# A change to a kernel

A Trainium2 kernel in Tile for eight cores. Each change is traced through the code before it is run; then its result is given, and at the end why.

## The inputs

From the reference program:

~~~python
kernel_name = 'mk_xattn_ffn_d1_seqx_r8_38d9ca'
~~~

The reference program's inputs, by name, type and shape, before any split over the cores:

~~~text
x: bfloat16 [8, 256, 256]
ctx_2048: bfloat16 [8, 1601, 256]
L0_xattn_W_fc: bfloat16 [256, 256]
L0_xattn_b_fc: bfloat16 [256]
L0_xattn_W_q: bfloat16 [256, 256]
L0_xattn_b_q: bfloat16 [256]
L0_xattn_W_k: bfloat16 [256, 256]
L0_xattn_b_k: bfloat16 [256]
L0_xattn_W_v: bfloat16 [256, 256, 1, 1]
L0_xattn_b_v: bfloat16 [256]
L0_ffn_gate_w: bfloat16 [256, 8]
L0_ffn_base_gate_up: bfloat16 [256, 1024]
L0_ffn_base_down: bfloat16 [512, 256]
L0_ffn_expert_gate_up: bfloat16 [8, 256, 1024]
L0_ffn_expert_down: bfloat16 [8, 512, 256]
~~~

## The kernel

This version passes the check below.

~~~python
import concourse.tile as tile
from concourse import bass, mybir
from concourse.masks import make_identity
F32 = mybir.dt.float32
BF = mybir.dt.bfloat16
FH = mybir.dt.float16
I32 = mybir.dt.int32
ACT = mybir.ActivationFunctionType
OP = mybir.AluOpType
AX = mybir.AxisListType
P = 128
NK = 1601
NT = 13
NP = NT * P
CH = [(0, 3), (3, 7), (7, 11), (11, 13)]
NSUB = 384
H = 16
DG = 16
E = 8
MARGIN = 65.0
FLAGS = 2 * H * P
CORES = ("core_a", "core_b", "hbm")
def input_shard_spec():
    return {"x": (CORES, None, None), "ctx_2048": (CORES, None, None)}
def ktile(j):
    return (j * P, min(P, NK - j * P))
class Kern:
    def __init__(self, tc, ins, outs):
        self.tc, self.nc, self.ins, self.out = tc, tc.nc, ins, outs[0]
    def bank(self, shape, dt):
        return self.ps["m"].tile(shape, dt, name="m")
    def warm(self, n):
        nc = self.nc
        ps = self.bank([P, 512], F32)
        for _ in range(n):
            nc.tensor.matmul(ps[:], lhsT=self.z[:, 0:P], rhs=self.z[:], start=True, stop=True)
    def load(self):
        nc, ins, sb = self.nc, self.ins, self.const
        x, ctx = ins["x"], ins["ctx_2048"]
        row = lambda n: ins[n][:].rearrange("(o f) -> o f", o=1)
        def rows(n, eng, part=1):
            t = sb.tile([part, 256], BF, name=n)
            eng.dma_start(out=t[:], in_=row(n) if part == 1 else row(n).broadcast_to([part, 256]))
            return t
        def wt(n):
            w = sb.tile([P, 2, 256], BF, name=n)
            src = ins["L0_xattn_" + n]
            nc.sync.dma_start_transpose(out=w[:], in_=src[:, :, 0, 0] if n == "W_v" else src[:, :])
            return w
        self.x = sb.tile([P, 2, 256], BF, name="x_sb")
        nc.scalar.dma_start(out=self.x[:], in_=x[0].rearrange("(t p) f -> p t f", p=P))
        self.bfr = rows("L0_xattn_b_fc", nc.gpsimd)
        self.bkr = rows("L0_xattn_b_k", nc.scalar)
        self.bqr = rows("L0_xattn_b_q", nc.scalar)
        self.cT = [sb.tile([P, 2, 512], BF, name=f"cT{a}") for a in range(4)]
        def cload(a):
            j0, j1 = CH[a]
            n = min(j1 * P, NK - 1) - j0 * P
            nc.sync.dma_start_transpose(out=self.cT[a][:, :, 0:n], in_=ctx[0, j0 * P : j0 * P + n, :])
        self.wfT = wt("W_fc")
        cload(0)
        self.wk0 = wt("W_k")
        cload(1)
        self.wq0 = wt("W_q")
        cload(2)
        cload(3)
        self.wvT = wt("W_v")
        last = NK - 1 - CH[3][0] * P
        with nc.allow_non_contiguous_dma(reason="one key row"):
            nc.scalar.dma_start(out=self.cT[3][:, :, last], in_=ctx[0, NK - 1, :].rearrange("(c p) -> p c", p=P))
        self.bfb = sb.tile([P, 256], BF, name="bfb")
        nc.sync.dma_start(out=self.bfb[:], in_=row("L0_xattn_b_fc").broadcast_to([P, 256]))
        self.bvb = rows("L0_xattn_b_v", nc.sync, P)
        self.gw = sb.tile([64, 4, E], BF, name="gw")
        nc.sync.dma_start(out=self.gw[:], in_=ins["L0_ffn_gate_w"][:, :].rearrange("(c p) e -> p c e", p=64))
        self.wgu, self.wd = [], []
        for e in range(E + 1):
            gu = ins["L0_ffn_base_gate_up"][:, :] if e == 0 else ins["L0_ffn_expert_gate_up"][e - 1]
            dn = ins["L0_ffn_base_down"][:, :] if e == 0 else ins["L0_ffn_expert_down"][e - 1]
            a = sb.tile([P, 4, 512], BF, name=f"wgu{e}")
            for half in range(2):
                nc.sync.dma_start(out=a[64 * half : 64 * half + 64], in_=gu[:, 512 * half : 512 * half + 512].rearrange("(c p) f -> p c f", p=64))
            b = sb.tile([P, 4, 256], BF, name=f"wd{e}")
            nc.sync.dma_start(out=b[:], in_=dn.rearrange("(c p) f -> p c f", p=P))
            self.wgu.append(a)
            self.wd.append(b)
    def consts(self):
        nc, sb = self.nc, self.const
        self.idb = sb.tile([P, P], BF, name="idb")
        make_identity(nc, self.idb[:])
        self.idh = sb.tile([P, P], FH, name="idh")
        nc.gpsimd.tensor_copy(out=self.idh[:], in_=self.idb[:])
        self.onec = sb.tile([P, 1], BF, name="onec")
        nc.gpsimd.memset(self.onec[:], 1.0)
        self.one = sb.tile([1, 1], BF, name="one")
        nc.vector.memset(self.one[:], 1.0)
        self.wqT = sb.tile([P, 2, H, 32], BF, name="wqT")
        self.wkT = sb.tile([P, 2, H, 32], BF, name="wkT")
        self.bpad = sb.tile([1, 2, H, 32], BF, name="bpad")
        nc.vector.memzero(self.bpad[:])
        nc.vector.memset(self.bpad[:, 0, :, 16:17], 1.0)
        self.pm = sb.tile([P, 2], F32, name="pm")
        nc.vector.memset(self.pm[:], 0.0)
        for j in range(4):
            nc.vector.memset(self.pm[32 * j : 32 * j + 32, j % 2 : j % 2 + 1], 0.25)
        nc.vector.memzero(self.wkT[:])
        nc.vector.memzero(self.wqT[:])
    def consts2(self):
        nc, sb = self.nc, self.const
        self.kT = [sb.tile([P, NP], FH, name=f"kT{g}") for g in range(4)]
        for g in range(4):
            nc.gpsimd.memset(self.kT[g][:, NK:NP], 0.0)
        self.Mp = sb.tile([P, 2, 4, 320], FH, name="Mp")
        nc.gpsimd.memzero(self.Mp[:])
        self.V = [sb.tile([P, H, 17], FH, name=f"V{j}") for j in range(NT)]
        nc.gpsimd.memset(self.V[NT - 1][:], 0.0)
        for j in range(NT):
            n = min(P, NK - j * P)
            nc.gpsimd.memset(self.V[j][:n, :, 16:17], 1.0)
    def pad(self, src, dst):
        self.nc.gpsimd.tensor_copy(out=dst[:].rearrange("p c h d -> p (c h) d")[:, :, 0:16], in_=src[:].rearrange("p c (h d) -> p (c h) d", d=16))
    def biasfc(self):
        nc, sb = self.nc, self.const
        self.bc = sb.tile([P, 10], F32, name="bc")
        ps = self.bank([P, 2], F32)
        for oc in range(2):
            nc.tensor.matmul(ps[:, oc : oc + 1], lhsT=self.bfr[:, oc * P : (oc + 1) * P], rhs=self.one[:], start=True, stop=True)
        nc.scalar.copy(self.bc[:, 8:10], ps[:])
    def biaskq(self):
        nc, sb = self.nc, self.const
        ps = self.bank([P, 8], F32)
        for k in range(2):
            for g in range(4):
                nc.tensor.matmul(ps[:, k * 4 + g : k * 4 + g + 1], lhsT=self.bpad[:, k, g * 4 : g * 4 + 4, :].rearrange("p h d -> p (h d)"), rhs=self.one[:], start=True, stop=True)
        nc.scalar.copy(self.bc[:, 0:8], ps[:])
        self.bq2 = sb.tile([P, 4], F32, name="bq2")
        nc.vector.tensor_scalar(out=self.bq2[:], in0=self.bc[:, 4:8], scalar1=self.pm[:, 1:2], scalar2=None, op0=OP.mult)
    def norm(self, srcs, outs, nm):
        nc, sb = self.nc, self.small
        n = range(len(srcs))
        mv = [sb.tile([P, 2], F32, name=f"{nm}{k}mv") for k in n]
        y = [sb.tile([P, 1], F32, name=f"{nm}{k}y") for k in n]
        t = [sb.tile([P, 1], F32, name=f"{nm}{k}t") for k in n]
        for k in n:
            nc.vector.bn_aggr(out=mv[k][:], in_=srcs[k])
        v = [mv[k][:, 1:2] for k in n]
        for k in n:
            nc.vector.tensor_scalar(out=v[k], in0=v[k], scalar1=1e-5, scalar2=256.0, op0=OP.add, op1=OP.mult)
        for k in n:
            nc.vector.tensor_scalar(out=y[k][:].bitcast(I32), in0=v[k].bitcast(I32), scalar1=-0.5, scalar2=1597463007.0, op0=OP.mult, op1=OP.add)
        for c in (3.0, 12.0):
            for k in n:
                nc.vector.scalar_tensor_tensor(out=t[k][:], in0=y[k][:], scalar=v[k], in1=y[k][:], op0=OP.mult, op1=OP.mult)
            for k in n:
                nc.vector.scalar_tensor_tensor(out=y[k][:], in0=t[k][:], scalar=c, in1=y[k][:], op0=OP.subtract, op1=OP.mult)
        for k in n:
            src, out = outs[k]
            nc.vector.tensor_scalar(out=out, in0=src, scalar1=mv[k][:, 0:1], scalar2=y[k][:, 0:1], op0=OP.subtract, op1=OP.mult)
    def norm1(self):
        nc = self.nc
        self.r = self.const.tile([P, 2, 256], FH, name="r")
        st = [self.small.tile([P, 6], F32, name=f"l1{t}st") for t in range(2)]
        for t in range(2):
            nc.vector.bn_stats(out=st[t][:], in_=self.x[:, t, :])
        self.norm([st[t][:] for t in range(2)], [(self.x[:, t, :], self.r[:, t, :]) for t in range(2)], "l1")
    def rtrans(self):
        nc = self.nc
        ps = self.bank([P, 2, 256], FH)
        for c in range(2):
            for t in range(2):
                nc.tensor.transpose(ps[:, c, t * P : (t + 1) * P], self.r[:, t, c * P : (c + 1) * P], self.idh[:])
        self.rT = self.const.tile([P, 2, 256], FH, name="rT")
        nc.vector.tensor_copy(out=self.rT[:], in_=ps[:])
    def refs(self):
        nc = self.nc
        self.refT = self.const.tile([P, 2, 256], FH, name="refT")
        for oc in range(2):
            ps = self.bank([P, 256], F32)
            for ic in range(2):
                nc.tensor.matmul(ps[:], lhsT=self.wfT[:, ic, oc * P : (oc + 1) * P], rhs=self.rT[:, ic, :], start=ic == 0, stop=ic == 1)
            self.relu("av"[oc], self.refT[:, oc, :], ps[:], oc)
    def relu(self, eng, out, in_, oc):
        nc = self.nc
        if eng == "a":
            nc.scalar.activation(out, in_, ACT.Relu, bias=self.bc[:, 8 + oc : 9 + oc])
        else:
            nc.vector.tensor_scalar(out=out, in0=in_, scalar1=self.bc[:, 8 + oc : 9 + oc], scalar2=0.0, op0=OP.add, op1=OP.max)
    def qgroup(self, g):
        nc = self.nc
        ps = self.bank([P, 256], F32)
        for c in range(2):
            nc.tensor.matmul(ps[:], lhsT=self.wqT[:, c, g * 4 : g * 4 + 4, :].rearrange("p h d -> p (h d)"), rhs=self.refT[:, c, :], start=c == 0, stop=c == 1)
        q = self.const.tile([P, 2, 2, P], FH, name=f"q0{g}")
        src = ps[:].rearrange("p (t q) -> p t q", t=2)
        nc.vector.tensor_scalar(out=q[:, :, 0, :], in0=src, scalar1=self.bc[:, 4 + g : 5 + g], scalar2=self.pm[:, 0:1], op0=OP.add, op1=OP.mult)
        nc.scalar.activation(q[:, :, 1, :], src, ACT.Identity, bias=self.bq2[:, g : g + 1], scale=self.pm[:, 1:2])
        self.q0.append(q)
    def residual(self, t):
        nc, sb = self.nc, self.const
        ps = self.bank([P, 256], F32)
        for c in range(2):
            nc.tensor.matmul(ps[:], lhsT=self.rT[:, c, t * P : (t + 1) * P], rhs=self.wfT[:, c, :], start=c == 0, stop=c == 1)
        xb = sb.tile([P, 256], F32, name=f"xb{t}")
        nc.gpsimd.tensor_add(out=xb[:], in0=self.x[:, t, :], in1=self.bvb[:])
        xr = sb.tile([P, 256], F32, name=f"xr{t}")
        nc.vector.tensor_add(out=xr[:], in0=ps[:], in1=self.bfb[:])
        nc.vector.scalar_tensor_tensor(out=xr[:], in0=xr[:], scalar=0.0, in1=xb[:], op0=OP.max, op1=OP.add)
        self.xr[t] = xr
    def sup(self, a, engs="av"):
        nc = self.nc
        j0, j1 = CH[a]
        n = min(j1 * P, NK) - j0 * P
        sT = self.const.tile([P, 2, 512], FH, name=f"supT{a}")
        ps = self.ps["aff"].tile([P, 2, 512], F32, name="aff")
        for oc in range(2):
            for ic in range(2):
                nc.tensor.matmul(ps[:, oc, :n], lhsT=self.wfT[:, ic, oc * P : (oc + 1) * P], rhs=self.cT[a][:, ic, :n], start=ic == 0, stop=ic == 1)
        for oc in range(2):
            self.relu(engs[oc], sT[:, oc, :n], ps[:, oc, :n], oc)
        self.supT.append(sT)
    def kgroup(self, a, g, act=False):
        nc = self.nc
        j0, j1 = CH[a]
        k0, n = j0 * P, min(j1 * P, NK) - j0 * P
        ps = self.bank([P, 512], F32)
        for c in range(2):
            nc.tensor.matmul(ps[:, :n], lhsT=self.wkT[:, c, g * 4 : g * 4 + 4, :].rearrange("p h d -> p (h d)"), rhs=self.supT[a][:, c, :n], start=c == 0, stop=c == 1)
        if act:
            nc.scalar.activation(self.kT[g][:, k0 : k0 + n], ps[:, :n], ACT.Identity, bias=self.bc[:, g : g + 1])
        else:
            nc.vector.tensor_scalar(out=self.kT[g][:, k0 : k0 + n], in0=ps[:, :n], scalar1=self.bc[:, g : g + 1], scalar2=None, op0=OP.add)
    def values(self, j):
        nc = self.nc
        ps = self.bank([P, 2, 256], F32)
        js = range(j, min(j + 2, NT))
        for jj in js:
            w = min(P, NK - jj * P)
            a = next(a for a in range(4) if CH[a][0] <= jj < CH[a][1])
            for c in range(2):
                nc.tensor.matmul(ps[:w, jj - j, :], lhsT=self.supT[a][:, c, (jj - CH[a][0]) * P : (jj - CH[a][0]) * P + w], rhs=self.wvT[:, c, :], start=c == 0, stop=c == 1)
        for jj in js:
            w = min(P, NK - jj * P)
            nc.vector.tensor_copy(out=self.V[jj][:w, :, 0:16], in_=ps[:w, jj - j, :].rearrange("p (h d) -> p h d", d=16))
    def maxima(self, t, g, b):
        nc = self.nc
        if b == 0:
            self.nm[t, g] = self.small.tile([P, 2, 2], F32, name="nm", bufs=4)
        nm = self.nm[t, g]
        pr = [self.bank([P, 512], F32) for r in range(2)]
        for r in range(2):
            s = slice(64 * r, 64 * r + 64)
            nc.tensor.matmul(pr[r][:, :NSUB], lhsT=self.q0[g][s, t, b, :], rhs=self.kT[g][s, :NSUB], start=True, stop=True)
        for r in range(2):
            nc.vector.tensor_reduce(out=nm[:, b, r : r + 1], in_=pr[r][:, :NSUB], axis=AX.X, op=OP.max, negate=True)
        if b == 1:
            self.setshift(t, g, MARGIN)
    def setshift(self, t, g, margin):
        self.nc.vector.tensor_scalar(out=self.Mp[:, t, g, :].rearrange("p (b x) -> p b x", b=2)[:, :, 16:128:64], in0=self.nm[t, g][:], scalar1=-margin, scalar2=None, op0=OP.add)
    def shift(self, t, g):
        nc = self.nc
        ps = self.bank([P, 2, P], FH)
        for b in range(2):
            nc.tensor.transpose(ps[:, b, :], self.Mp[:, t, g, b * P : (b + 1) * P], self.idh[:])
        qb = self.const.tile([P, 2, P], FH, name=f"qb{t}{g}")
        nc.vector.tensor_add(out=qb[:], in0=ps[:], in1=self.q0[g][:, t, :, :])
        self.qb[t, g] = qb
    def unit(self, t, g, j0):
        nc = self.nc
        if j0 == 0:
            self.pt[t, g] = self.work.tile([P, NT, 4, P], BF, name="pt", bufs=4)
        pt, qb = self.pt[t, g], self.qb[t, g]
        nj = min(2, NT - j0)
        ps = self.ps["aff"].tile([P, 2, 2, 256], F32, name="aff")
        for j in range(j0, j0 + nj):
            for r in range(2):
                s = slice(64 * r, 64 * r + 64)
                nc.tensor.matmul(ps[:, r, j - j0, :], lhsT=self.kT[g][s, j * P : (j + 1) * P], rhs=qb[s].rearrange("p b q -> p (b q)"), start=True, stop=True)
        nc.scalar.activation(pt[:, j0 : j0 + nj].rearrange("p k (r b) q -> p r k (b q)", r=2), ps[:, :, :nj, :], ACT.Exp)
    def weigh(self, t, g, part):
        nc = self.nc
        pt = self.pt[t, g]
        if part == 0:
            self.acc = [self.bank([P, 4, 17], F32) for r in range(2)]
        for j in range(0, 7) if part == 0 else range(7, NT):
            for h in range(4):
                for r in range(2):
                    s = slice(64 * r, 64 * r + 64)
                    nc.tensor.matmul(self.acc[r][:, h, :], lhsT=pt[s, j, h, :], rhs=self.V[j][s, g * 4 + h, :], start=(j == 0 and h == 0), stop=(j == NT - 1), skip_group_check=True)
    def attn(self, t, g):
        nc, acc = self.nc, self.acc
        rec = self.small.tile([P, 4], F32, name="rec", bufs=4)
        at = self.small.tile([P, 4, 17], F32, name="at", bufs=2)
        nc.vector.tensor_copy(out=at[:], in_=acc[0][:])
        nc.vector.tensor_add(out=at[:], in0=at[:], in1=acc[1][:])
        nc.gpsimd.tensor_copy(out=self.S[:, t, g * 4 : g * 4 + 4], in_=at[:, :, 16])
        nc.vector.reciprocal(out=rec[:], in_=at[:, :, 16])
        nc.vector.tensor_mul(out=at[:, :, 0:16], in0=at[:, :, 0:16], in1=rec[:].unsqueeze(2).to_broadcast([P, 4, 16]))
        nc.vector.tensor_add(out=self.x1[t][:, g * 64 : (g + 1) * 64].rearrange("p (h d) -> p h d", d=16), in0=at[:, :, 0:16], in1=self.xr[t][:, g * 64 : (g + 1) * 64].rearrange("p (h d) -> p h d", d=16))
        if g == 0:
            self.st[t] = self.small.tile([P, 4, 6], F32, name=f"l2{t}st")
        nc.vector.bn_stats(out=self.st[t][:, g, :], in_=self.x1[t][:, g * 64 : (g + 1) * 64])
    def norm2(self, t):
        nc = self.nc
        h = self.work.tile([P, 4, 2, 64], FH, name="h", bufs=2)
        self.norm([self.st[t][:]], [(self.x1[t][:].rearrange("p (c k) -> p c k", c=4).unsqueeze(2).to_broadcast([P, 4, 2, 64]), h[:])], f"l2{t}")
        self.h[t] = h
    def check(self):
        nc, sb = self.nc, self.small
        ok = sb.tile([P, 2 * H], F32, name="ok")
        ok2 = sb.tile([P, 2 * H], F32, name="ok2")
        cnt = sb.tile([P, 1], F32, name="cnt")
        cb = sb.tile([P, 1], BF, name="cb")
        s = self.S[:].rearrange("p t h -> p (t h)")
        nc.gpsimd.tensor_single_scalar(out=ok[:], in_=s, scalar=1e-30, op=OP.is_gt)
        nc.gpsimd.tensor_single_scalar(out=ok2[:], in_=s, scalar=1e33, op=OP.is_lt)
        nc.gpsimd.tensor_mul(out=ok[:], in0=ok[:], in1=ok2[:])
        nc.vector.tensor_reduce(out=cnt[:], in_=ok[:], axis=AX.X, op=OP.add)
        nc.gpsimd.tensor_copy(out=cb[:], in_=cnt[:])
        ps = self.bank([1, 1], F32)
        nc.tensor.matmul(ps[:], lhsT=cb[:], rhs=self.onec[:], start=True, stop=True)
        self.good = sb.tile([1, 1], I32, name="good")
        nc.vector.tensor_copy(out=self.good[:], in_=ps[:])
    def redo(self):
        nc = self.nc
        for t in range(2):
            for g in range(4):
                part = self.small.tile([P, 4, 4], F32, name="part", bufs=2)
                nm = self.small.tile([P, 2, 2], F32, name="nm", bufs=4)
                for b in range(2):
                    for a in range(4):
                        k0, n = CH[a][0] * P, min(CH[a][1] * P, NK) - CH[a][0] * P
                        for r in range(2):
                            s = slice(64 * r, 64 * r + 64)
                            ps = self.bank([P, 512], F32)
                            nc.tensor.matmul(ps[:, :n], lhsT=self.q0[g][s, t, b, :], rhs=self.kT[g][s, k0 : k0 + n], start=True, stop=True)
                            nc.vector.tensor_reduce(out=part[:, 2 * b + r, a : a + 1], in_=ps[:, :n], axis=AX.X, op=OP.max)
                nc.vector.tensor_reduce(out=nm[:].rearrange("p b r -> p (b r)"), in_=part[:], axis=AX.X, op=OP.max, negate=True)
                self.nm[t, g] = nm
                self.setshift(t, g, 0.0)
                self.shift(t, g)
                for j in range(0, NT, 2):
                    self.unit(t, g, j)
                self.weigh(t, g, 0)
                self.weigh(t, g, 1)
                self.attn(t, g)
            self.norm2(t)
            self.htrans(t)
            for f in self.ffn(t):
                f()
    def htrans(self, t):
        nc, h = self.nc, self.h[t]
        ps = self.bank([P, 4, P], FH)
        for c in range(4):
            nc.tensor.transpose(ps[:, c, :], h[:, c].rearrange("p a k -> p (a k)"), self.idh[:])
        hT = self.work.tile([P, 4, P], FH, name="hT", bufs=2)
        nc.vector.tensor_copy(out=hT[:], in_=ps[:])
        self.hT[t] = hT
    def logits(self, t):
        nc = self.nc
        ps = self.bank([P, E], F32)
        for c in range(4):
            nc.tensor.matmul(ps[:], lhsT=self.hT[t][0:64, c, :], rhs=self.gw[:, c, :], start=c == 0, stop=c == 3)
        self.lg[t] = self.small.tile([P, E], F32, name=f"lg{t}")
        nc.vector.tensor_copy(out=self.lg[t][:], in_=ps[:])
    def route(self, t):
        nc, sb, lg = self.nc, self.small, self.lg[t]
        m8 = sb.tile([P, 8], F32, name=f"m8{t}")
        nc.vector.max(out=m8[:], in_=lg[:])
        c = 0.5 if t == 0 else 1.0
        d = sb.tile([P, 1], F32, name=f"d{t}")
        nc.vector.tensor_sub(out=d[:], in0=m8[:, 0:1], in1=m8[:, 1:2])
        nc.scalar.activation(d[:], d[:], ACT.Tanh, scale=0.5)
        w = sb.tile([P, 2], F32, name=f"w{t}")
        nc.vector.tensor_scalar(out=w[:, 0:1], in0=d[:], scalar1=c, scalar2=None, op0=OP.mult)
        nc.vector.tensor_scalar(out=w[:, 1:2], in0=d[:], scalar1=-0.5 * c, scalar2=0.5 * c, op0=OP.mult, op1=OP.add)
        cm = sb.tile([P, E], F32, name=f"cm{t}")
        c1 = sb.tile([P, E], F32, name=f"c1{t}")
        nc.vector.tensor_scalar(out=c1[:], in0=lg[:], scalar1=m8[:, 0:1], scalar2=w[:, 0:1], op0=OP.is_ge, op1=OP.mult)
        nc.vector.tensor_scalar(out=cm[:], in0=lg[:], scalar1=m8[:, 1:2], scalar2=w[:, 1:2], op0=OP.is_ge, op1=OP.mult)
        nc.vector.tensor_add(out=cm[:], in0=cm[:], in1=c1[:])
        self.cm[t] = cm
    def gateup(self, t, e, part):
        nc = self.nc
        if part == 0:
            if t == 1:
                pp = self.ps["aff"].tile([P, 2, 4, P], F32, name="aff")
                self.pr[t, e] = (pp[:, 0], pp[:, 1])
            else:
                self.pr[t, e] = (self.bank([P, 4, P], F32)[:], self.bank([P, 4, P], F32)[:])
        pr, hT = self.pr[t, e], self.hT[t]
        for i in (2 * part, 2 * part + 1):
            for c in range(4):
                for r in range(2):
                    s = slice(64 * r, 64 * r + 64)
                    nc.tensor.matmul(pr[r][:, i, :], lhsT=self.wgu[e][s, c, i * P : (i + 1) * P], rhs=hT[s, c, :], start=c == 0, stop=c == 3)
    def silu(self, t, e):
        nc = self.nc
        gp, up = self.pr[t, e]
        th = self.work.tile([P, 4, P], FH, name="th", bufs=3)
        us = self.work.tile([P, 4, P], BF, name="us", bufs=3)
        ac = self.work.tile([P, 4, P], BF, name="ac", bufs=3)
        self.ac[t, e] = ac
        if t == 1:
            nc.scalar.activation(us[:], gp, ACT.Silu)
            nc.vector.tensor_mul(out=ac[:], in0=us[:], in1=up)
            return
        a = self.work.tile([P, 4, P], BF, name="a", bufs=3)
        nc.scalar.activation(th[:], gp, ACT.Tanh, scale=0.5)
        if e == E:
            nc.scalar.copy(us[:], up)
        else:
            nc.vector.tensor_copy(out=us[:], in_=up)
        nc.vector.scalar_tensor_tensor(out=a[:], in0=th[:], scalar=1.0, in1=gp, op0=OP.add, op1=OP.mult)
        nc.gpsimd.tensor_mul(out=ac[:], in0=a[:], in1=us[:])
    def down(self, t, e):
        nc = self.nc
        if t == 0:
            self.y = [self.bank([P, 256], F32)]
            for i in range(4):
                nc.tensor.matmul(self.y[0][:], lhsT=self.ac[t, e][:, i, :], rhs=self.wd[e][:, i, :], start=i == 0, stop=i == 3)
            return
        self.y = y = [self.bank([P, 256], F32) for r in range(2)]
        for i in range(4):
            for r in range(2):
                s = slice(64 * r, 64 * r + 64)
                nc.tensor.matmul(y[r][:], lhsT=self.ac[t, e][s, i, :], rhs=self.wd[e][s, i, :], start=i == 0, stop=i == 3)
    def add(self, t, e):
        nc, y = self.nc, self.y
        sc = (0.5 if t == 0 else 1.0) if e == 0 else self.cm[t][:, e - 1 : e]
        x1, z = self.x1[t][:], self.zt[:]
        last = self.o[:, t, :] if e == E else x1
        nc.vector.scalar_tensor_tensor(out=last if t == 0 else x1, in0=y[0][:], scalar=sc, in1=x1, op0=OP.mult, op1=OP.add)
        if t == 0:
            return
        if e == 0:
            nc.scalar.copy(z, y[1][:])
        elif e < E:
            yt = self.work.tile([P, 256], F32, name="yt", bufs=2)
            nc.scalar.activation(yt[:], y[1][:], ACT.Copy, scale=sc)
            nc.gpsimd.tensor_add(out=z, in0=z, in1=yt[:])
        else:
            nc.vector.tensor_add(out=x1, in0=x1, in1=z)
            nc.vector.scalar_tensor_tensor(out=last, in0=y[1][:], scalar=sc, in1=x1, op0=OP.mult, op1=OP.add)
    def ffn(self, t):
        L = [lambda: (self.logits(t), self.gateup(t, 0, 0)), lambda: (self.gateup(t, 0, 1), self.silu(t, 0), self.route(t))]
        for e in range(1, E + 1):
            L.append(lambda e=e: self.gateup(t, e, 0))
            L.append(lambda e=e: (self.gateup(t, e, 1), self.silu(t, e)))
            L.append(lambda e=e: (self.down(t, e - 1), self.add(t, e - 1)))
        L.append(lambda: (self.down(t, E), self.add(t, E)))
        return L
    def run(self):
        tc, nc = self.tc, self.nc
        from contextlib import ExitStack
        ET = mybir.EngineType
        with ExitStack() as es:
            self.const = es.enter_context(tc.sbuf_pool(name="const", bufs=1))
            self.work = es.enter_context(tc.sbuf_pool(name="work", bufs=2))
            self.small = es.enter_context(tc.sbuf_pool(name="small", bufs=2))
            self.ps = {n: es.enter_context(tc.psum_pool(name=n, bufs=b)) for n, b in (("aff", 2), ("m", 4))}
            sb = self.const
            self.load()
            with tc.manual_schedule(engines={ET.PE, ET.Activation}):
                self.compute()
            good = nc.values_load(self.good[0:1, 0:1], min_val=0, max_val=2 * H * P, skip_runtime_bounds_check_because="a count of 2 * H * P flags")
            with tc.If(good < FLAGS, preferred_fallthrough_block=False):
                self.redo()
            every = self.work.tile([P, NT, 4, P], BF, name="pt", bufs=4)[:].rearrange("p a b c -> p (a b c)")[:, 0:4096].rearrange("p (r f) -> p r f", r=8)
            with tc.collective(replica_groups=[list(range(8))], shared_outs=[every], sems=1) as cc:
                (recv,) = cc.sems
                cc.remote_dma_broadcast_einops(every, self.o[:].rearrange("p t f -> p (t f)"), remote_sem=recv, repeat="R p f -> S p R f")
                cc.wait_inc(recv, 16, acquire=[every])
            nc.sync.dma_start(out=self.out[:, :, :].rearrange("r (t p) f -> p r t f", p=P), in_=every.rearrange("p r (t f) -> p r t f", t=2))
    def compute(self):
        nc, sb = self.nc, self.const
        self.S = sb.tile([P, 2, H], F32, name="S")
        self.x1 = [sb.tile([P, 256], F32, name=f"x1{t}") for t in range(2)]
        self.o = sb.tile([P, 2, 256], BF, name="o")
        self.zt = sb.tile([P, 256], F32, name="zt")
        self.supT, self.q0 = [], []
        for n in ("qb", "pt", "hT", "h", "cm", "ac", "xr", "pr", "lg", "nm", "st"):
            setattr(self, n, {})
        self.z = sb.tile([P, 512], BF, name="zeros")
        nc.vector.memset(self.z[:], 0.0)
        nc.scalar.activation(sb.tile([P, 1], BF, name="first")[:], self.z[:, 0:1], ACT.Exp)
        self.warm(8)
        self.consts()
        for k, r in ((0, self.bkr), (1, self.bqr)):
            nc.gpsimd.tensor_copy(out=self.bpad[:, k, :, 0:16], in_=r[:].rearrange("p (h d) -> p h d", d=16))
        self.pad(self.wk0, self.wkT)
        self.pad(self.wq0, self.wqT)
        self.consts2()
        self.norm1()
        self.biasfc()
        self.sup(0, "aa")
        self.biaskq()
        self.warm(1)
        self.rtrans()
        self.kgroup(0, 0, True)
        self.warm(1)
        self.refs()
        self.sup(1, "av")
        self.qgroup(0)
        self.kgroup(1, 0, True)
        self.maxima(0, 0, 0)
        self.sup(2, "aa")
        self.maxima(0, 0, 1)
        self.kgroup(2, 0, True)
        self.sup(3, "aa")
        self.kgroup(0, 1, True)
        self.kgroup(3, 0, True)
        self.shift(0, 0)
        self.unit(0, 0, 0)
        self.unit(0, 0, 2)
        self.qgroup(1)
        self.unit(0, 0, 4)
        self.maxima(0, 1, 0)
        self.kgroup(1, 1)
        units = [(t, g, j) for t in range(2) for g in range(4) for j in range(0, NT, 2)]
        K = lambda a, g: lambda: self.kgroup(a, g, a in (1, 2))
        Q = lambda g: lambda: self.qgroup(g)
        MX = lambda t, g, b: lambda: self.maxima(t, g, b)
        SH = lambda t, g: lambda: self.shift(t, g)
        V = lambda j: lambda: self.values(j)
        RS = lambda t: lambda: self.residual(t)
        WA = lambda t, g: lambda: self.weigh(t, g, 0)
        WB = lambda t, g: lambda: (self.weigh(t, g, 1), self.attn(t, g))
        N2 = lambda: self.norm2(0)
        HT = lambda: self.htrans(0)
        WM = lambda n: lambda: self.warm(n)
        f0, f1 = self.ffn(0), self.ffn(1)
        side = {
            3: [MX(0, 1, 1), V(0)], 4: [V(2)], 5: [SH(0, 1), V(4)], 6: [K(0, 2)], 7: [Q(2)], 8: [MX(0, 2, 0), K(2, 1)], 9: [MX(0, 2, 1), V(6)], 10: [K(3, 1)],
            11: [K(1, 2)], 12: [SH(0, 2), V(8)], 13: [K(0, 3)], 14: [Q(3), K(2, 2)], 15: [MX(0, 3, 0), V(10)], 16: [MX(0, 3, 1), K(3, 2)], 17: [V(12), RS(0)], 18: [WA(0, 0)],
            19: [SH(0, 3), WB(0, 0)], 20: [K(1, 3)], 21: [WA(0, 1)], 22: [WB(0, 1), K(2, 3)], 23: [MX(1, 0, 0)], 24: [MX(1, 0, 1), K(3, 3)], 25: [WA(0, 2)], 26: [SH(1, 0), WB(0, 2)],
            27: [MX(1, 1, 0)], 28: [WA(0, 3)], 29: [WB(0, 3), N2], 30: [MX(1, 1, 1)], 31: [RS(1), WM(1)], 32: [SH(1, 1), WM(1)], 33: [WM(1)], 34: [WM(1)], 35: [HT, WM(1)],
            36: [MX(1, 2, 0)], 37: [MX(1, 2, 1)], 40: [SH(1, 2)],
        }
        late = f0[:6] + [WA(1, 0), WB(1, 0)] + f0[6:8] + [MX(1, 3, 0)] + f0[8:9] + [MX(1, 3, 1)] + f0[9:12] + [SH(1, 3), WA(1, 1), WB(1, 1)] + f0[12:19] + [WA(1, 2), WB(1, 2)] + f0[19:23]
        rest = f0[23:]
        k = 0
        for u in range(3, len(units)):
            self.unit(*units[u])
            for f in side.get(u, []):
                f()
            if u >= 36:
                m = (u - 35) * len(late) // 20
                for f in late[k:m]:
                    f()
                k = m
        WA(1, 3)()
        WB(1, 3)()
        self.norm2(1)
        for f in rest[:3]:
            f()
        self.warm(5)
        self.htrans(1)
        for i, f in enumerate(f1):
            if i == 1:
                rest[3]()
            if i == 9:
                self.check()
            f()
def kernel(tc, ins, outs):
    Kern(tc, ins, outs).run()
~~~

## The check

Each version is built for the chip and then run in the instruction-level simulator with its race detector on. The run must end, and the outputs must be finite and agree with the reference within bounds. A version can fail by a data race, a semaphore race, a deadlock, NaN or inf, wrong values, a read of memory that it has not written, or a refusal by the build. The simulator fills memory that was never written with NaN and refuses most reads of bytes that still belong to an earlier tile. Tile gives a tile its slot at its first write; tiles of one tag take their slots in the order in which the code first writes them, while other ready work may be reordered; a deadlock over slots is found when the kernel is built. The race detector takes semaphore waits and drains, with what follows from them, as order. Queue order serves between TensorE's matmuls and transposes, except in the row-tile case below; on another engine it does not order a compute instruction's write after an earlier compute instruction's read, whatever the distance. It also counts as data races, when nothing orders them, two engines on one PSUM bank and 32-partition quadrant, reads included; two matmuls from different row tiles of one tiling mode into one bank and quadrant; and two Pool instructions in which different Q7 cores both read or both write the same 16 partitions, the cores being counted from each operand's start partition. A wait on an engine's compute instruction covers its earlier compute instructions. Most reads of SBUF or PSUM bytes last written under another tensor's name are refused, padding included.

## Change 1, to the kernel above

~~~diff
--- before.py
+++ after.py
@@ -308,18 +308,17 @@
         nc, sb = self.nc, self.small
         ok = sb.tile([P, 2 * H], F32, name="ok")
         ok2 = sb.tile([P, 2 * H], F32, name="ok2")
-        cnt = sb.tile([P, 1], F32, name="cnt")
-        cb = sb.tile([P, 1], BF, name="cb")
+        cb = sb.tile([P, 2 * H], BF, name="cb")
         s = self.S[:].rearrange("p t h -> p (t h)")
         nc.gpsimd.tensor_single_scalar(out=ok[:], in_=s, scalar=1e-30, op=OP.is_gt)
         nc.gpsimd.tensor_single_scalar(out=ok2[:], in_=s, scalar=1e33, op=OP.is_lt)
-        nc.gpsimd.tensor_mul(out=ok[:], in0=ok[:], in1=ok2[:])
-        nc.vector.tensor_reduce(out=cnt[:], in_=ok[:], axis=AX.X, op=OP.add)
-        nc.gpsimd.tensor_copy(out=cb[:], in_=cnt[:])
-        ps = self.bank([1, 1], F32)
-        nc.tensor.matmul(ps[:], lhsT=cb[:], rhs=self.onec[:], start=True, stop=True)
+        nc.gpsimd.tensor_mul(out=cb[:], in0=ok[:], in1=ok2[:])
+        ps = self.bank([1, 2 * H], F32)
+        nc.tensor.matmul(ps[:], lhsT=self.onec[:], rhs=cb[:], start=True, stop=True)
+        tot = sb.tile([1, 1], F32, name="tot")
+        nc.vector.tensor_reduce(out=tot[:], in_=ps[:], axis=AX.X, op=OP.add)
         self.good = sb.tile([1, 1], I32, name="good")
-        nc.vector.tensor_copy(out=self.good[:], in_=ps[:])
+        nc.gpsimd.tensor_copy(out=self.good[:], in_=tot[:])
     def redo(self):
         nc = self.nc
         for t in range(2):
@@ -414,7 +413,7 @@
         nc.gpsimd.tensor_mul(out=ac[:], in0=a[:], in1=us[:])
     def down(self, t, e):
         nc = self.nc
-        if t == 0:
+        if t == 0 or e == E:
             self.y = [self.bank([P, 256], F32)]
             for i in range(4):
                 nc.tensor.matmul(self.y[0][:], lhsT=self.ac[t, e][:, i, :], rhs=self.wd[e][:, i, :], start=i == 0, stop=i == 3)
@@ -429,18 +428,17 @@
         sc = (0.5 if t == 0 else 1.0) if e == 0 else self.cm[t][:, e - 1 : e]
         x1, z = self.x1[t][:], self.zt[:]
         last = self.o[:, t, :] if e == E else x1
-        nc.vector.scalar_tensor_tensor(out=last if t == 0 else x1, in0=y[0][:], scalar=sc, in1=x1, op0=OP.mult, op1=OP.add)
-        if t == 0:
+        if t == 1 and e == E:
+            nc.gpsimd.tensor_add(out=x1, in0=x1, in1=z)
+        nc.vector.scalar_tensor_tensor(out=last, in0=y[0][:], scalar=sc, in1=x1, op0=OP.mult, op1=OP.add)
+        if t == 0 or e == E:
             return
         if e == 0:
             nc.scalar.copy(z, y[1][:])
-        elif e < E:
+        else:
             yt = self.work.tile([P, 256], F32, name="yt", bufs=2)
             nc.scalar.activation(yt[:], y[1][:], ACT.Copy, scale=sc)
             nc.gpsimd.tensor_add(out=z, in0=z, in1=yt[:])
-        else:
-            nc.vector.tensor_add(out=x1, in0=x1, in1=z)
-            nc.vector.scalar_tensor_tensor(out=last, in0=y[1][:], scalar=sc, in1=x1, op0=OP.mult, op1=OP.add)
     def ffn(self, t):
         L = [lambda: (self.logits(t), self.gateup(t, 0, 0)), lambda: (self.gateup(t, 0, 1), self.silu(t, 0), self.route(t))]
         for e in range(1, E + 1):
@@ -461,7 +459,9 @@
             sb = self.const
             self.load()
             with tc.manual_schedule(engines={ET.PE, ET.Activation}):
-                self.compute()
+                rest = self.compute()
+            with tc.manual_schedule(engines={ET.PE, ET.Activation, ET.DVE}):
+                self.tail(*rest)
             good = nc.values_load(self.good[0:1, 0:1], min_val=0, max_val=2 * H * P, skip_runtime_bounds_check_because="a count of 2 * H * P flags")
             with tc.If(good < FLAGS, preferred_fallthrough_block=False):
                 self.redo()
@@ -536,29 +536,37 @@
             27: [MX(1, 1, 0)], 28: [WA(0, 3)], 29: [WB(0, 3), N2], 30: [MX(1, 1, 1)], 31: [RS(1), WM(1)], 32: [SH(1, 1), WM(1)], 33: [WM(1)], 34: [WM(1)], 35: [HT, WM(1)],
             36: [MX(1, 2, 0)], 37: [MX(1, 2, 1)], 40: [SH(1, 2)],
         }
-        late = f0[:6] + [WA(1, 0), WB(1, 0)] + f0[6:8] + [MX(1, 3, 0)] + f0[8:9] + [MX(1, 3, 1)] + f0[9:12] + [SH(1, 3), WA(1, 1), WB(1, 1)] + f0[12:19] + [WA(1, 2), WB(1, 2)] + f0[19:23]
-        rest = f0[23:]
-        k = 0
+        T = lambda c, *fs: [(c, f) for f in fs]
+        F = [(0.75 if i > 1 and i % 3 == 1 else 0.55, f) for i, f in enumerate(f0)]
+        WW = lambda g: T(0.65, WA(1, g)) + T(0.6, WB(1, g))
+        late = F[:4] + F[4:6] + T(0.65, WA(1, 0)) + T(0.6, WB(1, 0)) + F[6:8] + T(0.35, MX(1, 3, 0)) + F[8:9] + T(0.35, MX(1, 3, 1)) + F[9:12] + T(0.3, SH(1, 3)) + WW(1) + F[12:18] + WW(2) + F[18:23] + T(0.65, WA(1, 3))
+        total = sum(c for c, _ in late)
+        k, spent = 0, 0.0
         for u in range(3, len(units)):
             self.unit(*units[u])
             for f in side.get(u, []):
                 f()
             if u >= 36:
-                m = (u - 35) * len(late) // 20
-                for f in late[k:m]:
-                    f()
-                k = m
-        WA(1, 3)()
-        WB(1, 3)()
+                while k < len(late) and spent + late[k][0] / 2 < total * (u - 35) / 19.4:
+                    spent += late[k][0]
+                    late[k][1]()
+                    k += 1
+        return f0, f1
+    def tail(self, f0, f1):
+        self.weigh(1, 3, 1)
+        self.attn(1, 3)
         self.norm2(1)
-        for f in rest[:3]:
-            f()
-        self.warm(5)
+        f0[23]()
+        f0[24]()
+        self.down(0, E - 1)
+        self.warm(3)
         self.htrans(1)
-        for i, f in enumerate(f1):
-            if i == 1:
-                rest[3]()
-            if i == 9:
+        self.add(0, E - 1)
+        f1[0]()
+        f1[1]()
+        f0[26]()
+        for i, f in enumerate(f1[2:]):
+            if i == 6:
                 self.check()
             f()
 def kernel(tc, ins, outs):
~~~

### Trace

1. The hunks, in order.
   - `check`: `cnt` goes. `cb` becomes [P, 32] BF and is written by a Pool multiply. The matmul now has `onec` as `lhsT` and output [1, 32] in tag "m". New `tot` [1, 1] F32; `good` is written by Pool.
   - `down`: `t == 1, e == E` takes the one-bank form with K = 128.
   - `add`: for t = 1, e = E the `z` sum moves to Pool, ahead of one DVE op.
   - `run`: `compute` and `tail` sit in two manual schedules, the second also fixing DVE.
   - `compute`: `late` becomes a list of (cost, function); a running cost replaces the count `m`. `weigh(1, 3, 0)` joins `late`.
   - `tail`: new order around `down(0, E-1)`, `htrans(1)` and `add(0, E-1)`; `check` is called at `i == 6`.

2. `check`. `onec` is [P, 1] and `cb` is [P, 32], both BF, so the product is [1, 32] F32, 128 bytes of one bank. DVE reduces PSUM into SBUF `tot`. Pool copies `tot` (SBUF) into `good`, so Pool touches no PSUM, which the Trainium skill forbids it. Values of `cb` are 0 or 1, sums reach at most 128 per column and 4096 in all, equal to `FLAGS` = 2·16·128. Every operand has a writer.

3. `down`/`add` for t = 1, e = 8. `ac[1, 8]` is [P, 4, P] and `wd[8]` is [P, 4, 256]; four K = 128 matmuls give the sum that two K = 64 halves gave before. `z` holds e = 0 to 7 of the upper half, since `nc.scalar.copy(z, y[1][:])` runs at e = 0 and the Pool add at e = 1..7. At e = 8, `x1 = x1 + z`, then `last = y·sc + x1`. The arithmetic is complete. For t = 1 and e < E, `last` is `x1`, the same destination as before. All are tracked tile accesses, so the cross-engine waits come from dependencies.

4. Does the new `late` still contain everything? `ffn` yields 2 + 24 + 1 = 27 entries. `F[:4]`, `[4:6]`, `[6:8]`, `[8:9]`, `[9:12]`, `[12:18]`, `[18:23]` cover 0..22. `tail` runs `f0[23]`, `f0[24]`, then `down(0, 7)` and `add(0, 7)` (entry 25 split), then `f0[26]`. Between that `down` and `add`, `self.y` is not replaced, because `warm` and `htrans` leave it alone. Nothing is lost.

5. The pacing, by numbers. A weight of 0.75 goes to i = 4, 7, 10, 13, 16, 19, 22, giving 5.25; the other sixteen give 8.8. The extras are 1.25 (t = 1, g = 0), 0.7 (MX), 0.3 (SH), 2.5 (two WW) and 0.65, so `total` = 19.45. The threshold per unit is 19.45/19.4 = 1.0026 times n = u − 35.
   - u = 36, threshold 1.003: F0 (0.275) and F1 (0.825) run; F2 (1.375) does not.
   - u = 37, 2.005: F2 (1.375) and F3 (1.925) run; F4 (2.575) does not.
   - u = 38, 3.008: F4 runs; F5 (2.95 + 0.275 = 3.225) does not.
   - u = 39, 4.010: F5 runs (3.225), then WA(1, 0) at 3.5 + 0.325 = 3.825 runs; WB(1, 0) at 4.15 + 0.3 = 4.45 does not.
   - u = 40, 5.013: `self.unit(*units[40])`, then `side[40]`, and only then WB(1, 0).
   The pair WA(1, 0), WB(1, 0) is therefore split, with `40: [SH(1, 2)]` in the gap.

6. Is there a bank for that `shift(1, 2)`? Tag "m" has 4 slots of one bank each.
   - F5 is `gateup(0, 2, 0)`, because e = 2 starts at entry 5. With t = 0 it takes `(self.bank([P, 4, P], F32)[:], self.bank([P, 4, P], F32)[:])`: two slots. The other halves (i = 2, 3) and the reads in `silu(0, 2)` are in F6, after WB(1, 0) in `late`. Both slots stay held.
   - WA(1, 0) runs `self.acc = [self.bank([P, 4, 17], F32) for r in range(2)]`: two more. Their remaining matmuls (j = 7..12) and their readers in `attn` are in WB(1, 0). Both stay held.
   - Then `shift` runs `ps = self.bank([P, 2, P], FH)` and writes it by `nc.tensor.transpose`: a fifth live tile of a four-slot tag.
   The earlier F4 bank (`down(0, 0)`) can be freed by `add(0, 0)`, and the maxima banks of u = 36, 37 by their reductions, but those only let the four tiles above in.

7. Can the transposes step aside? `compute` runs under `tc.manual_schedule(engines={ET.PE, ET.Activation})`, so PE instructions keep the code's order. That order is gateup(0, 2, 0), weigh(1, 0, 0), unit 40, the transposes of `shift(1, 2)`, weigh(1, 0, 1), gateup(0, 2, 1). The transposes wait for a slot. A slot of `acc` needs weigh(1, 0, 1), behind them on PE. A slot of `pr[0, 2]` needs gateup(0, 2, 1), also behind them. Neither ACT nor DVE can free one alone: `attn` reads accumulators that later matmuls still write, and `silu` reads whole gate and up tiles. The wait closes on itself.

8. Was the placement different before? The old count was 6 + 2 + 2 + 1 + 1 + 1 + 3 + 3 + 7 + 2 + 4 = 32. At u = 39, m = 4·32//20 = 6, ending with F5; at u = 40, m = 8, so WA and WB both came after `SH(1, 2)`. At that shift only two banks were held by gateup, so the old order fits in four slots. The margin in step 5 is 3.825 against 4.010 and 4.45 against 4.010, well beyond float rounding.

9. Remaining places, briefly.
   - `SH(1, 3)` has 9.15 spent before it and runs at n = 10 (u = 45), ahead of unit 49, which needs `qb[1, 3]`.
   - `WA(1, 3)` has 18.8 + 0.325 = 19.125 against 19.049 at u = 54 and 20.05 at u = 55, so it comes after the `pt` blocks it reads, and the loop consumes all of `late`.
   - In `tail`, `f0[23]` takes two banks beside any `acc` still held, but `attn(1, 3)` comes earlier and frees those. `down(0, 7)`, `warm` and `htrans` then take one bank each. That closes.
   - `check` at `i == 6` of `f1[2:]` follows `attn(1, 3)`, so `S` is complete.

10. Weighing. Arithmetic, operands and coverage in `check`, `down`, `add` and `tail` hold. The one fault is the fifth "m" tile at u = 40 with PE order fixed. It does not depend on timing, and slot deadlocks are found when the kernel is built, before any simulated access. The forecast is a deadlock over PSUM slots.

Verdict before the run: it deadlocks (chance of passing: 4 in 100).

### Result

The version deadlocked.

~~~text
concourse.bass_interp.DeadlockException: Deadlock detected!
Tile m_1562 (needed by I-1563, InstMatmult from kernel.py::263) is waiting for a slot of tag 'm' (without tag= or offset=, a tile's tag is its name) of pool 'm' (bufs=4); all of that tag's slots are held by m_1480, m_1481, m_1498, m_1499.
If the tiles on a line above must be live at the same time, raise bufs= for their tag or give some of them another tag.
Core 0, ins I-1564, InstMatmult from kernel.py::263 deadlocked waiting for instruction I-1563, InstMatmult from kernel.py::263 to start in instruction I-1564
Core 0, ins I-1566, InstTensorTensor from kernel.py::265 deadlocked waiting for instruction I-1564, InstMatmult from kernel.py::263 to complete in instruction I-1566
Core 0, ins I-1566, InstTensorTensor from kernel.py::265 deadlocked waiting for instruction I-1563, InstMatmult from kernel.py::263 to complete in instruction I-1566
Core 0, ins I-1567, InstMatmult from kernel.py::288 deadlocked waiting for instruction I-1564, InstMatmult from kernel.py::263 to start in instruction I-1567
Core 0, ins I-1568, InstMatmult from kernel.py::288 deadlocked waiting for instruction I-1567, InstMatmult from kernel.py::288 to start in instruction I-1568
Core 0, ins I-1569, InstMatmult from kernel.py::288 deadlocked waiting for instruction I-1568, InstMatmult from kernel.py::288 to start in instruction I-1569
Core 0, ins I-1571, InstMatmult from kernel.py::288 deadlocked waiting for instruction I-1570, InstMatmult from 
~~~

## Trying a fix

Steps 5 to 7 found this: m_1562 is the bank of `shift(1, 2)` (transposes I-1563 and I-1564, line 263), while m_1480, m_1481, m_1498 and m_1499 are likely `pr[0, 2]` and `acc`. The repair must place that shift before either pair is taken; unit 39 qualifies.

~~~diff
--- before.py
+++ after.py
@@ -535,5 +535,5 @@
             19: [SH(0, 3), WB(0, 0)], 20: [K(1, 3)], 21: [WA(0, 1)], 22: [WB(0, 1), K(2, 3)], 23: [MX(1, 0, 0)], 24: [MX(1, 0, 1), K(3, 3)], 25: [WA(0, 2)], 26: [SH(1, 0), WB(0, 2)],
             27: [MX(1, 1, 0)], 28: [WA(0, 3)], 29: [WB(0, 3), N2], 30: [MX(1, 1, 1)], 31: [RS(1), WM(1)], 32: [SH(1, 1), WM(1)], 33: [WM(1)], 34: [WM(1)], 35: [HT, WM(1)],
-            36: [MX(1, 2, 0)], 37: [MX(1, 2, 1)], 40: [SH(1, 2)],
+            36: [MX(1, 2, 0)], 37: [MX(1, 2, 1)], 39: [SH(1, 2)],
         }
         T = lambda c, *fs: [(c, f) for f in fs]
~~~

At unit 39 the side entry precedes F5 and WA(1, 0), so only banks that DVE can free are live. `nm` is complete from unit 37, and `qb[1, 2]` is first read at unit 42. No side entry then interrupts the later pairs: each gateup pair plus `acc` makes four. The remaining risk is a fault in `tail`, where DVE order is fixed and which the deadlock hid; counting its slots shows none. Chance of passing: 88 in 100.

The patched version passed the check.

The run confirms that the slot cycle is gone and that `tail` hid no second fault; the patched version was not run on a chip. The patch cures the fault and gives up no part of the change, only one unit between `maxima(1, 2, 1)` and the shift. "The repair must place that shift before either pair is taken" is too strong: either pair alone leaves two slots, so `41: [SH(1, 2)]`, after WB(1, 0), also has room by count. "Only banks that DVE can free are live" leaves out ACT: the Tanh of `silu(0, 1)` also reads a gate bank. That Tanh comes earlier in ACT's order, so the slot count stands.

## Why change 1 failed

A tile takes its slot at its first write, and a tag's slots return only when the last accesses of its tiles are done. Where the schedule fixes PE order, a transpose that needs a slot cannot stand ahead of the matmuls that must finish before one returns. The check's own text gives the slot rule, and `manual_schedule` the order. Before the change, the count gave m = 6 and then 8, so both halves of the weighing followed the shift.

On a chip. The build stops while the instructions are being ordered, so no program exists and nothing reaches a chip.

The trace in hindsight. The forecast of the trace was right, by the right cause. Step 5 decided it, with step 6 counting the five tiles and step 7 closing the cycle; step 8 shows the old placement. The message confirms the tag, the four slots and a matmul-type PE instruction waiting. Its tile numbers fit the holders that the try called likely: the sixteen numbers between m_1481 and m_1498 match the sixteen matmuls of `gateup(0, 2, 0)`, and the 62 between m_1499 and m_1562 match the 56 matmuls of `weigh(1, 0, 0)` and the tile, four matmuls and activation of unit 40.

Recounted, these hold: 5.25 + 8.8 + 1.25 + 0.7 + 0.3 + 2.5 + 0.65 = 19.45; 32 entries before; 4·32//20 = 6 and 5·32//20 = 8; WA(1, 3) at 19.125 against 19.049 and 20.05.

The first result settles the slot cycle alone. The other readings, in steps 2, 3, 4 and 9, were not run in the failing version; the patched version keeps those lines, `late` and its pacing included, and passes.

To carry over. When issue order is re-paced in a schedule that fixes PE order, recompute which entry runs at each unit. Wherever a tile of a tag is first written, count the tiles of that tag whose last accesses depend on instructions later in the fixed order; they must leave a slot free.
